# A change to a kernel

A Trainium2 kernel in raw Bass. Each change is traced through the code before it is run; then its result is given, and at the end why.

## The inputs

The reference program's inputs, by name, type and shape:

~~~text
x: float32 [128, 64, 128]
adj: float32 [128, 64, 64]
L0_gnn_W1: float32 [128, 64]
L0_gnn_b1: float32 [128]
L0_gnn_W2: float32 [128, 128]
L0_gnn_b2: float32 [128]
L0_gnn_Wa: float32 [128, 128]
L0_gnn_Wd1: float32 [128, 128]
L0_gnn_bd1: float32 [128]
L0_gnn_Wd2: float32 [128, 128]
L0_gnn_bd2: float32 [128]
L1_gnn_W: float32 [128, 128]
L1_gnn_b_lin: float32 [128]
L1_gnn_att_w1: float32 [128, 256]
L1_gnn_att_b1: float32 [128]
L1_gnn_att_w2: float32 [1, 128]
L1_gnn_att_b2: float32 [1]
L1_gnn_mlp_w1: float32 [128, 256]
L1_gnn_mlp_b1: float32 [128]
L1_gnn_mlp_w2: float32 [128, 128]
L1_gnn_mlp_b2: float32 [128]
L2_gnn_W: float32 [128, 128]
L2_gnn_b: float32 [128]
L3_gnn_W_msg: float32 [256, 128]
L3_gnn_W_upd: float32 [256, 128]
~~~

## The kernel

This version passes the check below. Parts that the changes do not touch are left out, as marked.

~~~python
from contextlib import ExitStack
import concourse.bass as bass
import numpy as np
from concourse import mybir
F32 = mybir.dt.float32
I32 = mybir.dt.int32
ALU = mybir.AluOpType
ACT = mybir.ActivationFunctionType
AX = mybir.AxisListType.X
P = 128
GRAPHS, NODES = 128, 64
NG = 64
CUTOFF = 5.0
TILES = GRAPHS // 2
PAIRS = NODES * NODES
BANK = 512
GT = 8
GROUPS = TILES // GT
GB = GT * P // BANK
CHAINS = 8 // (2 * GB)
LN2 = float(np.log(2.0))
OFFSETS = np.linspace(0.0, CUTOFF, NG, dtype=np.float32)
COEFF = float(np.float32(-0.5) / ((OFFSETS[1] - OFFSETS[0]) * (OFFSETS[1] - OFFSETS[0])))
EXP_CAP = 2.0 ** 60
MIN_NORM = 1e-15
MAX_NORM = 1.0 - 0.004
ONE_LESS = 1.0 - 1e-7
SMALL_SQ = 1.0 / 64
LN_EPS = 1e-5
class Chain:
    def __init__(self, nc, sem, name):
        self.nc, self.sem, self.done = nc, sem(name), 0
        self.signals = {kind: sem(name + "_" + kind) for kind in ("load", "late", "store", "side")}
        self.signalled = {kind: 0 for kind in self.signals}
        self.first = []
        self.steps, self.per_turn = None, None
    def put(self, engine, emit, kind=None, at=0, first=None):
        at += self.done
        for s, count in [(self.sem, at)] * bool(at) + [(self.signals[k], n) for k, n in first]:
            engine.wait_ge(s, count)
        if kind is None:
            emit().then_inc(self.sem, 1)
        else:
            emit(self.signals[kind])
    def step(self, engine, emit):
        first, self.first = self.first, []
        if self.steps is None:
            self.put(engine, emit, first=first)
            self.done += 1
        else:
            self.steps.append((engine, emit, None, self.count, first))
            self.count += 1
    def beside(self, kind, engine, emit, signals):
        if self.steps is None:
            self.put(engine, emit, kind, first=self.first)
        else:
            self.steps.append((engine, emit, kind, self.count, self.first))
        self.signalled[kind] += signals
    def side(self, engine, emit, after=False):
        kept = self.first
        if after:
            self.through("side")
        self.beside("side", engine, lambda s: emit().then_inc(s, 1), 1)
        self.first = kept
    def transfer(self, kind, pairs):
        self.beside(kind, self.nc.sync, lambda s: [self.nc.sync.dma_start(dst, src).then_inc(s, 16)
                                                   for dst, src in pairs], 16 * len(pairs))
    def through(self, kind):
        self.first = self.first + [(kind, self.signalled[kind])]
    def write(self, body, turn, n):
        before = dict(self.signalled)
        self.steps, self.count = [], 0
        body(turn, n)
        steps, self.steps = self.steps, None
        self.per_turn = {kind: self.signalled[kind] - before[kind] for kind in before}
        self.signalled = before
        return steps
def loop_together(turns, chains, body):
    for turn in range(turns):
        lists = [c.write(body, turn, n) for n, c in enumerate(chains)]
        for steps in zip(*lists):
            for c, (engine, emit, kind, at, first) in zip(chains, steps):
                c.put(engine, emit, kind, at, first)
        for c in chains:
            c.done += c.count
            for kind in c.signalled:
                c.signalled[kind] += c.per_turn[kind]
def build(nc, t, out):
    V, A, PE, GP, SP = nc.vector, nc.scalar, nc.tensor, nc.gpsimd, nc.sync
    ctx = ExitStack()
    with ctx:
        def sem(name):
            return ctx.enter_context(nc.semaphore(name))
        def sb(name, shape, dt=F32, where=ctx):
            return where.enter_context(nc.sbuf_tensor(name, shape, dt))
        def dram(name, shape):
            return nc.dram_tensor(name, shape, F32, kind="Internal").ap()
        PS = ctx.enter_context(nc.psum_tensor("PS", [P, 8, BANK], F32))
        def tiles(ap):
            return ap.rearrange("(t p) d -> p t d", p=P)
        x_in = tiles(t["x"].rearrange("b n d -> (b n) d"))
        x_out = tiles(out.rearrange("b n d -> (b n) d"))
        adj_pairs = t["adj"].rearrange("b i j -> b (i j)")
        adj_rows = tiles(t["adj"].rearrange("b i j -> (b i) j"))
        adjT_rows = tiles(t["adjT"].rearrange("b j i -> (b j) i"))
        adj_sq = dram("adj_sq", [GRAPHS, PAIRS])
        x1_d = dram("x1_d", [GRAPHS * NODES, P])
        h_d = dram("h_d", [GRAPHS * NODES, P])
        hw_d = dram("hw_d", [GRAPHS * NODES, P])
        hs_d = dram("hs_d", [GRAPHS * NODES, P])
        att_d = dram("att_d", [GRAPHS * NODES, NODES])
        chains = [Chain(nc, sem, f"chain_{n}") for n in range(CHAINS)]
        cur = [chains[0], 0]
        def v(emit): cur[0].step(V, emit)
        def a(emit): cur[0].step(A, emit)
        def pe(emit): cur[0].step(PE, emit)
        def gp(emit): cur[0].step(GP, emit)
        def together(body):
            def one(turn, n):
                cur[0], cur[1] = chains[n], n
                body(turn * CHAINS + n, n)
            loop_together(GROUPS // CHAINS, chains, one)
            cur[0], cur[1] = chains[0], 0
            for c in chains:
                c.through("side")
                if c.signalled["store"]:
                    c.through("store")
                c.step(SP, lambda: SP.nop())
        def load(pairs):
            cur[0].transfer("load", pairs)
            cur[0].through("load")
        def store(pairs): cur[0].transfer("store", pairs)
        def stored(): cur[0].through("store")
        def beside(): cur[0].through("side")
        def const(name, shape):
            return sb(name, shape)
        W = {n: const("w_" + n, [P, P]) for n in
             ("WaT", "W2T", "Wd1T", "Wd2T", "WT", "Wm1LT", "Wm1RT", "Wm2T", "Wg", "Wmsg_s", "Wmsg_r", "Wub", "WsT", "WrT")}
# ... lines 139 to 141 left out
        w2sel = const("w2sel", [P, 64])
        cols = {n: const("c_" + n, [P, 1]) for n in
                ("b1", "b2", "b2l", "bd1", "bd1l", "att_b1", "mlp_b1", "att_w2", "att_b2", "off", "hb2")}
        rows = {n: const("r_" + n, [P, P]) for n in ("bd2", "hb", "mlp_b2", "L2_b")}
        ident = const("ident", [P, P])
        ones = const("ones", [P, NODES])
        big = sb("big", [P, TILES * P + NODES])
# ... lines 149 to 158 left out
        gp(lambda: GP.memset(ones[:], 1.0))
        gp(lambda: GP.memset(big[:, TILES * P:], 0.0))
        gp(lambda: GP.memset(w2sel[:], 0.0))
        gp(lambda: GP.iota(off_i[0:NG, :], [[0, 1]], base=0, channel_multiplier=1))
        gp(lambda: GP.iota(off_i[NG:P, :], [[0, 1]], base=0, channel_multiplier=1))
        def column(ap):
            return ap.rearrange("(p o) -> p o", o=1)
        def across(ap):
            return ap.rearrange("(o n) -> o n", o=1).broadcast_to([P, ap.shape[0]])
        load([
            (W["WaT"][:], t["WaT"]), (W["W2T"][:], t["W2T"]), (W["Wd1T"][:], t["Wd1T"]),
# ... lines 170 to 175 left out
            (W1two[0:NG, :], t["W1T"]), (W1two[NG:P, :], t["W1T"]),
            (cols["b1"][:], column(t["L0_gnn_b1"])), (cols["b2"][:], column(t["L0_gnn_b2"])),
            (cols["bd1"][:], column(t["L0_gnn_bd1"])), (cols["att_b1"][:], column(t["L1_gnn_att_b1"])),
            (cols["mlp_b1"][:], column(t["L1_gnn_mlp_b1"])),
            (cols["att_w2"][:], t["L1_gnn_att_w2"].rearrange("o p -> p o")),
            (cols["att_b2"][:], across(t["L1_gnn_att_b2"])),
            (rows["bd2"][:], across(t["L0_gnn_bd2"])), (rows["hb"][:], across(t["L1_gnn_b_lin"])),
            (rows["mlp_b2"][:], across(t["L1_gnn_mlp_b2"])), (rows["L2_b"][:], across(t["L2_gnn_b"])),
        ])
        early = ExitStack()
        ad = sb("ad", [P, PAIRS], where=early)
        chains[0].transfer("late", [(ad[:], adj_pairs)])
        v(lambda: V.tensor_copy(w2sel[:, 32:33], cols["att_w2"][:]))
        v(lambda: V.tensor_copy(cols["off"][:], off_i[:]))
        v(lambda: V.tensor_scalar(cols["off"][:], cols["off"][:], -CUTOFF, 1.0 / (NG - 1), ALU.mult, ALU.mult))
        v(lambda: V.tensor_scalar(cols["bd1l"][:], cols["bd1"][:], -LN2, None, ALU.add))
        v(lambda: V.tensor_scalar(cols["att_b2"][:], cols["att_b2"][:], 0.5, None, ALU.mult))
        pe(lambda: PE.transpose(PS[:, 0, 0:P], W["Wmsg_s"][:], ident[:]))
        pe(lambda: PE.transpose(PS[:, 1, 0:P], W["Wmsg_r"][:], ident[:]))
        v(lambda: V.tensor_copy(W["WsT"][:], PS[:, 0, 0:P]))
        v(lambda: V.tensor_copy(W["WrT"][:], PS[:, 1, 0:P]))
        v(lambda: V.memset(tmpc[:], -LN2))
        pe(lambda: PE.matmul(PS[:, 2, 0:8], W["W2T"][:], tmpc[:], start=True, stop=True))
        v(lambda: V.tensor_tensor(cols["b2l"][:], cols["b2"][:], PS[:, 2, 0:1], ALU.add))
        pe(lambda: PE.matmul(PS[:, 0, 0:P], W["WsT"][:], W["Wub"][:], start=True, stop=True))
        pe(lambda: PE.matmul(PS[:, 1, 0:P], W["WrT"][:], W["Wub"][:], start=True, stop=True))
        v(lambda: V.tensor_copy(W3[:, 0:P], PS[:, 0, 0:P]))
        v(lambda: V.tensor_copy(W3[:, 2 * P:3 * P], PS[:, 1, 0:P]))
        def ts(o, i, s1, op0, s2=None, op1=None):
            if op1 is None:
                v(lambda: V.tensor_scalar(o, i, s1, None, op0))
            else:
                v(lambda: V.tensor_scalar(o, i, s1, s2, op0, op1))
        def tt(o, x, y, op):
            v(lambda: V.tensor_tensor(o, x, y, op))
        def stt(o, x, s, y, op0, op1):
            v(lambda: V.scalar_tensor_tensor(o, x, s, y, op0, op1))
        def recip(o, i):
            v(lambda: V.reciprocal(o, i))
        def act(o, i, f, scale=1.0, bias=0.0):
            a(lambda: A.activation(o, i, f, bias=bias, scale=scale))
        def rsum(o, i):
            v(lambda: V.tensor_reduce(o, i, AX, ALU.add))
        def series(o, q):
            ts(o, q, 1.0 / 11, ALU.mult)
            for d in (9, 7, 5, 3):
                stt(o, o, 1.0 / d, q, ALU.add, ALU.mult)
            ts(o, o, 1.0, ALU.add)
        def artanh_over(o, q, z, ratio, m, w):
            act(w, ratio, ACT.Ln)
            ts(m, z, 0.1, ALU.max)
            recip(m, m)
            stt(w, w, 0.5, m, ALU.mult, ALU.mult)
            series(o, q)
            tt(w, w, o, ALU.subtract)
            ts(m, q, SMALL_SQ, ALU.is_ge)
            tt(w, w, m, ALU.mult)
            tt(o, o, w, ALU.add)
        def artanh(o, z, q, ratio, m, w):
            ts(m, z, -1.0, ALU.mult, 1.0, ALU.add)
            recip(m, m)
            stt(ratio, z, 1.0, m, ALU.add, ALU.mult)
            tt(q, z, z, ALU.mult)
            artanh_over(o, q, z, ratio, m, w)
            tt(o, o, z, ALU.mult)
# ... lines 241 to 256 left out
        def bc(col):
            return col.unsqueeze(2).broadcast_to([P, GT, P])
        def brow(row):
            return row[:].unsqueeze(1).broadcast_to([P, GT, P])
        def flat(buf):
            return buf[:].rearrange("p t d -> p (t d)")
        def S(n):
            return smalls[cur[1]][:, n, :]
        def place(n, width=P):
            first = (2 * cur[1] + n) * GB
            return PS[:, first:first + GB * width // P, :].rearrange("p b (t d) -> p (b t) d", d=width)
        def columns(n):
            return place(n).rearrange("p t d -> p (t d)")
        def norm_relu(X, XC, SQ, H, extra=None, read_beside=False):
            rsum(S(0), X[:])
            ts(S(0), S(0), 1.0 / P, ALU.mult)
# ... lines 273 to 281 left out
            stt(H[:], XC[:], 0.0, bc(S(1)), ALU.max, ALU.mult)
        def turn_tiles(SRC, n, DST, beside=False):
            to = place(n)
            def go():
                for k in range(GT):
                    last = PE.transpose(to[:, k, :], SRC[:, k, :], ident[:])
                return last
# ... lines 289 to 294 left out
            act(flat(DST), columns(n), ACT.Copy)
        def wide(at, parts, beside=False):
            to = columns(at)
            def go():
                for c in range(GB):
                    for n, (w, cols_of) in enumerate(parts):
                        last = PE.matmul(to[:, c * BANK:(c + 1) * BANK], w, cols_of(c),
                                         start=n == 0, stop=n == len(parts) - 1)
                return last
            if beside:
                cur[0].side(PE, go, after=True)
            else:
                pe(go)
        def half(buf):
            return lambda c: flat(buf)[:, c * BANK:(c + 1) * BANK]
        def per_tile(n, lhs, rhs, width=P):
            region = place(n, width)
            def go():
                for k in range(GT):
                    last = PE.matmul(region[:, k, :], lhs(k), rhs(k), start=True, stop=True)
                return last
            pe(go)
            return region
        def ssp(o, i, bias, bias_l):
            act(o, i, ACT.Exp, bias=bias)
            ts(o, o, EXP_CAP, ALU.min)
            act(o, o, ACT.Ln, scale=0.5, bias=half_col[:])
            stt(o, i, bias_l, o, ALU.add, ALU.max)
        v(lambda: V.memset(half_col[:], 0.5))
        def squares(o, X, SQ):
            act(SQ[:], X[:], ACT.Square)
            rsum(o, SQ[:])
        def side(o, x, y, op):
            cur[0].side(GP, lambda: GP.tensor_tensor(o, x, y, op))
        def buffers(names, tag, where, width=P):
            return [[sb(f"{n}{tag}{c}", [P, GT, width], where=where) for n in names] for c in range(CHAINS)]
        with ExitStack() as c1:
            bufs = buffers(("X", "XC", "SQ", "H", "HT"), "1", c1)
            def prepare(g, n):
                X, XC, SQ, H, HT = bufs[n]
                load([(X[:], x_in[:, bass.ds(g * GT, GT), :])])
                norm_relu(X, XC, SQ, H, read_beside=True)
                turn_tiles(H, 0, HT, beside=True)
                wide(1, [(W["WaT"][:], half(HT))], beside=True)
                rf, sums = rfT[:, bass.ds(g * (GT * P), GT * P)], columns(1)
                cur[0].side(A, lambda: A.activation(rf, sums, ACT.Copy), after=True)
            for c in chains:
                c.side(SP, lambda: SP.nop())
            for c in chains[1:]:
                c.step(SP, lambda: SP.nop())
            together(prepare)
        early.close()
        nc.all_engine_barrier()
        yT = sb("yT", [P, TILES * P])
        with ExitStack() as c2:
            filter_stage(nc, c2, PS, adj_pairs, adj_sq, rfT, yT, W1two, W["W2T"], cols)
        nc.all_engine_barrier()
        U = big[:, 0:TILES * NODES].rearrange("p (t j) -> p t j", j=NODES)
        VT = big[:, TILES * NODES:2 * TILES * NODES].rearrange("p (t j) -> p t j", j=NODES)
        VP = sb("VP", [P, TILES, NODES])
        with ExitStack() as c3:
            bufs = buffers(("X", "XC", "SQ", "H", "HT", "MX"), "3", c3)
            pair_bufs = buffers(("y2", "a1", "den", "n1", "q", "z", "m", "w", "T", "oy"), "q", c3, NODES)
            def between(g, n):
                X, XC, SQ, H, HT, MX = bufs[n]
                y2, a1, den, n1, q, z, m, w, T, oy = (x[:] for x in pair_bufs[n])
                nodes = bass.ds(g * GT, GT)
                stored()
                cur[0].transfer("late", [(X[:], x_in[:, nodes, :])])
                to = columns(0)
                pe(lambda: [PE.matmul(to[:, c * BANK:(c + 1) * BANK], W["Wd1T"][:],
                                      yT[:, bass.ds(g * (GT * P) + c * BANK, BANK)],
                                      start=True, stop=True) for c in range(GB)][-1])
                ssp(flat(HT), columns(0), cols["bd1"][:], cols["bd1l"][:])
                cur[0].through("late")
                side(X[:], X[:], brow(rows["bd2"]), ALU.add)
                y3 = per_tile(1, lambda k: HT[:, k, :], lambda k: W["Wd2T"][:])
                beside()
                tt(X[:], y3, X[:], ALU.add)
                store([(tiles(x1_d)[:, nodes, :], X[:])])
                norm_relu(X, XC, SQ, H)
                side(SQ[:], H[:], H[:], ALU.mult)
                turn_tiles(H, 0, HT)
# ... lines 378 to 380 left out
                rsum(S(2), SQ[:])
                side(XC[:], MX[:], brow(rows["hb"]), ALU.mult)
                squares(S(3), MX, SQ)
                act(S(5), S(2), ACT.Sqrt)
# ... lines 385 to 418 left out
                tt(H[:], H[:], bc(S(19)), ALU.mult)
                turn_tiles(H, 0, HT, beside=True)
                squares(S(20), H, SQ)
                x2, x2_1 = S(20), S(21)
                v(lambda: V.tensor_copy(x2_all[:, nodes], x2))
                ts(x2_1, x2, -1.0, ALU.mult, 1.0, ALU.add)
                ts(S(22), x2, -2.0, ALU.mult, 1.0, ALU.add)
# ... lines 426 to 433 left out
                series(S(25), S(24))
                tt(S(25), S(25), S(23), ALU.mult)
                tt(S(25), S(25), x2_1, ALU.mult)
                cs = S(25)
                v(lambda: V.tensor_copy(cs_all[:, nodes], cs))
                beside()
                r = per_tile(0, lambda k: HT[:, k, :], lambda k: WrlT[:], 2 * P)
                act(XC[:], r[:, :, 0:P], ACT.Copy)
                tt(SQ[:], r[:, :, P:2 * P], bc(cs), ALU.mult)
                store([(tiles(h_d)[:, nodes, :], H[:]), (tiles(hw_d)[:, nodes, :], XC[:]),
                       (tiles(hs_d)[:, nodes, :], SQ[:])])
                act(MX[:], HT[:], ACT.Square)
                first = 2 * GB * cur[1]
                def dots():
                    for k in range(GT):
                        for b in range(2):
                            ri = slice(b * NODES, (b + 1) * NODES)
                            cj = slice(k * NODES, (k + 1) * NODES)
                            PE.matmul(PS[ri, first, cj], HT[:, k, ri], HT[:, k, ri], start=True, stop=True)
                            last = PE.matmul(PS[ri, first + 1, cj], ones[:], MX[:, k, ri], start=True, stop=True)
                    return last
                pe(dots)
                G = PS[:, first, 0:GT * NODES].rearrange("p (t j) -> p t j", j=NODES)
                Y2 = PS[:, first + 1, 0:GT * NODES].rearrange("p (t j) -> p t j", j=NODES)
                def of_i(col):
                    return col.unsqueeze(2).broadcast_to([P, GT, NODES])
                act(y2, Y2, ACT.Copy)
                side(den, y2, of_i(x2), ALU.mult)
# ... lines 462 to 482 left out
                tt(T, T, a1, ALU.mult)
                beside()
                tt(VT[:, nodes, :], oy, T, ALU.mult)
                tt(m, T, of_i(x2_1), ALU.mult)
                tt(VP[:, nodes, :], m, of_i(x2_1), ALU.mult)
                stt(U[:, nodes, :], m, -1.0, n1, ALU.mult, ALU.mult)
            together(between)
        nc.all_engine_barrier()
        with ExitStack() as c4:
            attend_stage(nc, c4, PS, hw_d, hs_d, att_d, big, w2sel, cols)
        nc.all_engine_barrier()
        with ExitStack() as c5:
            bufs = buffers(("X", "XC", "SQ", "H", "ST", "UU", "AV", "AB", "ABT"), "5", c5)
            pair_bufs = buffers(("at", "am"), "p", c5, NODES)
            for c in range(CHAINS):
                for buf in bufs[c][-3:]:
                    v(lambda buf=buf: V.memset(buf[:], 0.0))
            nc.all_engine_barrier()
            def two_blocks(buf):
                return [(slice(0, NODES), buf[0:NODES, :, 0:NODES]), (slice(NODES, P), buf[NODES:P, :, NODES:P])]
            def finish(g, n):
                X, XC, SQ, H, ST, UU, AV, AB, ABT = bufs[n]
                at, am = pair_bufs[n]
                nodes = bass.ds(g * GT, GT)
                cur[0].transfer("load", [(at[:], tiles(att_d)[:, nodes, :]), (am[:], adj_rows[:, nodes, :]),
                                         (H[:], tiles(h_d)[:, nodes, :])])
                stored()
                cur[0].transfer("late", [(X[:], tiles(x1_d)[:, nodes, :])]
                                + [(blk, adj_rows[r, nodes, :]) for r, blk in two_blocks(AB)]
                                + [(blk, adjT_rows[r, nodes, :]) for r, blk in two_blocks(ABT)])
                cur[0].through("load")
                ts(at[:], at[:], 0.5, ALU.mult, 0.5, ALU.add)
                side(UU[:], H[:], bc(cs_all[:, nodes]), ALU.mult)
                turn_tiles(UU, 1, SQ, beside=True)
                tt(am[:], am[:], at[:], ALU.mult)
                tt(at[:], am[:], U[:, nodes, :], ALU.mult)
# ... lines 519 to 621 left out
CHUNK = 1024
QUARTERS = PAIRS // CHUNK
N_CHUNKS = TILES * 2 * QUARTERS
HALF = PAIRS // 2
H_BUFS, GATE_BUFS, PR_BUFS = 6, 3, 2
POSTS_BEHIND = 4
POSTS_AFTER = (1, 2, 3, 2)
SQUARES_AFTER = (0, 1)
GAUSS_AFTER = 2
G_BUFS = 3
def filter_stage(nc, own, PS, adj_pairs, adj_sq, rfT, yT, W1two, W2T, cols):
    V, A, PE, GP, SP = nc.vector, nc.scalar, nc.tensor, nc.gpsimd, nc.sync
    def sem(name):
        return own.enter_context(nc.semaphore(name))
    def sb(name, shape):
        return own.enter_context(nc.sbuf_tensor(name, shape, F32))
    G = [sb(f"f_gauss{n}", [P, PAIRS]) for n in range(G_BUFS)]
    A2 = [[sb(f"f_sq{h}{b}", [P, HALF]) for b in range(2)] for h in range(2)]
    H = [sb(f"f_h{n}", [P, CHUNK]) for n in range(H_BUFS)]
    GATE = [sb(f"f_gate{n}", [P, CHUNK]) for n in range(GATE_BUFS)]
    PR = [sb(f"f_prod{n}", [P, CHUNK]) for n in range(PR_BUFS)]
# ... lines 643 to 646 left out
    def place(c):
        return c // 8, (c % 8) // 2, c % 2
    def pre(b):
        return PS[:, 2 * b:2 * b + 2, :].rearrange("p b n -> p (b n)")
    def post(c):
        return PS[:, 4 + 2 * (c % 2):6 + 2 * (c % 2), :].rearrange("p b n -> p (b n)")
    def sp_program():
        def load_adj(tile):
            if tile >= G_BUFS:
                SP.wait_ge(s_pre, (tile - G_BUFS + 1) * 8)
            for b in range(2):
                SP.dma_start(G[tile % G_BUFS][b * NG:(b + 1) * NG, :],
                             adj_pairs[2 * tile + b:2 * tile + b + 1, :].broadcast_to([NG, PAIRS])
                             ).then_inc(s_adj[tile % G_BUFS], 16)
        def load_squares(tile, h, b):
            if tile >= 1:
                SP.wait_ge(s_gate, (tile - 1) * 8 + 4 * h + 2 + b + 1)
            row = adj_sq[2 * tile + b:2 * tile + b + 1, h * HALF:(h + 1) * HALF]
            SP.dma_start(A2[h][b][:], row.broadcast_to([P, HALF])).then_inc(s_sq[h][b], 16)
        load_adj(0)
        load_adj(1)
        for tile in range(TILES):
            for h in range(2):
                for b in range(2):
                    load_squares(tile, h, b)
                if h == 0 and tile + 2 < TILES:
                    load_adj(tile + 2)
    def act_program():
        def half_of(tile, h):
            return G[tile % G_BUFS][:, h * HALF:(h + 1) * HALF]
        def squares(tile, h):
            if h == 0:
                A.wait_ge(s_adj[tile % G_BUFS], (tile // G_BUFS + 1) * 32)
            A.activation(half_of(tile, h), half_of(tile, h), ACT.Square, bias=cols["off"][:]).then_inc(s_diff, 1)
        def gauss(tile):
            for h in range(2):
                A.wait_ge(s_diff, 2 * tile + h + 1)
                A.activation(half_of(tile, h), half_of(tile, h), ACT.Exp, scale=COEFF).then_inc(s_gauss, 1)
        for h in range(2):
            squares(0, h)
        gauss(0)
        for c in range(N_CHUNKS):
            tile, q, b = place(c)
            A.wait_ge(s_pre, c + 1)
            if c >= H_BUFS:
                A.wait_ge(s_post, c - H_BUFS + 1)
            A.activation(H[c % H_BUFS][:], pre(b), ACT.Softplus, bias=cols["b1"][:]).then_inc(s_ssp, 1)
            if b == 1 and tile + 1 < TILES:
                if q in SQUARES_AFTER:
                    squares(tile + 1, SQUARES_AFTER.index(q))
                if q == GAUSS_AFTER:
                    gauss(tile + 1)
    def pe_program():
        def filters(tile, q):
            PE.wait_ge(s_gauss, 2 * tile + q // 2 + 1)
            if tile or q:
                PE.wait_ge(s_ssp, tile * 8 + 2 * q)
            for n in range(2):
                for b in range(2):
                    r = slice(b * NG, (b + 1) * NG)
                    last = PE.matmul(PS[:, 2 * b + n, :], W1two[r, :],
                                     G[tile % G_BUFS][r, q * CHUNK + n * BANK:q * CHUNK + (n + 1) * BANK],
                                     start=True, stop=True)
                    if n == 1:
                        last.then_inc(s_pre, 1)
        def messages(c):
            PE.wait_ge(s_ssp, c + 1)
            if c >= 2:
                PE.wait_ge(s_prod, c - 1)
            for n in range(2):
                last = PE.matmul(PS[:, 4 + 2 * (c % 2) + n, :], W2T[:], H[c % H_BUFS][:, n * BANK:(n + 1) * BANK],
                                 start=True, stop=True)
            last.then_inc(s_post, 1)
        c = -POSTS_BEHIND
        for tile in range(TILES):
            for q in range(QUARTERS):
                filters(tile, q)
                for _ in range(POSTS_AFTER[q]):
                    if c >= 0:
                        messages(c)
                    c += 1
        while c < N_CHUNKS:
            messages(c)
            c += 1
    def by_pair(ap):
        return ap.rearrange("p (i j) -> p i j", j=NODES)
    def gp_program():
        for c in range(N_CHUNKS):
            tile, q, b = place(c)
            h = q // 2
            GP.wait_ge(s_sq[h][b], (tile + 1) * 16)
            if c >= GATE_BUFS:
                GP.wait_ge(s_prod, c - GATE_BUFS + 1)
            node = tile * P + b * NODES
            rf = rfT[:, node:node + NODES].unsqueeze(1).broadcast_to([P, CHUNK // NODES, NODES])
            squares = A2[h][b][:, (q % 2) * CHUNK:(q % 2 + 1) * CHUNK]
            GP.tensor_tensor(by_pair(GATE[c % GATE_BUFS][:]), rf, by_pair(squares), ALU.mult).then_inc(s_gate, 1)
    def dve_program():
        def total(c):
            tile, q, b = place(c)
            first = tile * P + b * NODES + q * (CHUNK // NODES)
            V.wait_ge(s_prod, c + 1)
            V.tensor_reduce(yT[:, first:first + CHUNK // NODES], by_pair(PR[c % PR_BUFS][:]), AX,
                            ALU.add).then_inc(s_sum, 1)
        for c in range(N_CHUNKS):
            V.wait_ge(s_post, c + 1)
            V.wait_ge(s_gate, c + 1)
            if c >= PR_BUFS:
                V.wait_ge(s_sum, c - PR_BUFS + 1)
            V.scalar_tensor_tensor(PR[c % PR_BUFS][:], post(c), cols["b2l"][:], GATE[c % GATE_BUFS][:],
                                   ALU.add, ALU.mult).then_inc(s_prod, 1)
            if c:
                total(c - 1)
        total(N_CHUNKS - 1)
    sp_program()
    act_program()
    pe_program()
    gp_program()
    dve_program()
DT = 8
DOT_GROUPS = TILES // DT
def attend_stage(nc, own, PS, hw_d, hs_d, att_d, uv, w2sel, cols):
    V, A, PE, GP, SP = nc.vector, nc.scalar, nc.tensor, nc.gpsimd, nc.sync
    def sem(name):
        return own.enter_context(nc.semaphore(name))
    def sb(name, shape):
        return own.enter_context(nc.sbuf_tensor(name, shape, F32))
    Q = [sb(f"a_q{b}", [P, PAIRS]) for b in range(2)]
    QV, QU = sb("a_qv", [P, PAIRS]), sb("a_qu", [P, PAIRS])
    ST = [sb(f"a_w{b}", [P, P]) for b in range(2)]
    SI = [sb(f"a_silu{n}", [P, CHUNK]) for n in range(2)]
    ATT = sb("a_att", [P, BANK])
    VS, US = sb("a_vs", [P, NODES]), sb("a_us", [P, NODES])
    Z = 7
    att_out = att_d.rearrange("(g m q i) j -> g q m (i j)", g=DOT_GROUPS, q=4, i=BANK // NODES)
    s_w = [sem(f"s_w{b}") for b in range(2)]
    s_ones, s_v, s_u, s_q = sem("s_ones"), sem("s_v"), sem("s_u"), sem("s_q")
    s_vs, s_us = sem("s_vs"), sem("s_us")
    s_first, s_silu, s_dot = sem("s_first"), sem("s_silu"), sem("s_dot")
    s_tanh, s_out = sem("s_tanh"), sem("s_out")
    def rows_of(b):
        return slice(b * NODES, (b + 1) * NODES)
    def before(engine, s, count):
        if count > 0:
            engine.wait_ge(s, count)
    def by_pair(ap):
        return ap.rearrange("p (i j) -> p i j", j=NODES)
    square = [NODES, NODES, NODES]
    def sp_program():
        for tile in range(TILES):
            for b in range(2):
                before(SP, s_first, (tile - 1) * 8 + 4 * b + 4)
                row = slice(tile * P + b * NODES, tile * P + (b + 1) * NODES)
                SP.dma_start(ST[b][rows_of(b), :], hw_d[row, :]).then_inc(s_w[b], 16)
                SP.dma_start(ST[b][rows_of(1 - b), :], hs_d[row, :]).then_inc(s_w[b], 16)
    def gp_program():
        for b in range(2):
            GP.memset(Q[b][rows_of(1 - b), :], 1.0).then_inc(s_ones, 1)
        GP.wait_ge(s_ones, 2)
        for b in range(2):
            o = by_pair(Q[b][rows_of(1 - b), :])
            GP.affine_select(out=o, in_=o, compare_op=ALU.is_equal, fill=0.0, base=0,
                             pattern=[[-1, NODES], [0, NODES]], channel_multiplier=1).then_inc(s_ones, 1)
        for tile in range(TILES):
            for b in range(2):
                r = rows_of(b)
                before(GP, s_q, (tile - 1) * 2 + b + 1)
                GP.wait_ge(s_vs, tile * 2 + b + 1)
                GP.affine_select(out=by_pair(QV[r, :]), in_=VS[r, :].unsqueeze(2).broadcast_to(square),
                                 compare_op=ALU.is_equal, fill=0.0, base=0,
                                 pattern=[[0, NODES], [-1, NODES]], channel_multiplier=1).then_inc(s_v, 1)
                GP.wait_ge(s_us, tile * 2 + b + 1)
                GP.affine_select(out=by_pair(QU[r, :]), in_=US[r, :].unsqueeze(1).broadcast_to(square),
                                 compare_op=ALU.is_equal, fill=0.0, base=0,
                                 pattern=[[-1, NODES], [0, NODES]], channel_multiplier=1).then_inc(s_u, 1)
    def dve_program():
        def copy_uv(tile, b):
            r = rows_of(b)
            v, u = (TILES + tile) * NODES, tile * NODES
            V.tensor_copy(VS[r, :], uv[r, v:v + NODES]).then_inc(s_vs, 1)
            V.tensor_copy(US[r, :], uv[r, u:u + NODES]).then_inc(s_us, 1)
        for b in range(2):
            copy_uv(0, b)
        for tile in range(TILES):
            for b in range(2):
                r = rows_of(b)
                V.wait_ge(s_v, tile * 2 + b + 1)
                V.wait_ge(s_u, tile * 2 + b + 1)
                if tile + 1 < TILES:
                    copy_uv(tile + 1, b)
                before(V, s_first, (tile - 1) * 8 + 4 * b + 4)
                V.tensor_tensor(Q[b][r, :], QV[r, :], QU[r, :], ALU.add).then_inc(s_q, 1)
    def pe_program():
        def first(n):
            tile, b, c = n // 8, (n // 4) % 2, n % 4
            if c == 0:
                PE.wait_ge(s_q, tile * 2 + b + 1)
                PE.wait_ge(s_w[b], (tile + 1) * 32)
            before(PE, s_silu, n - 1)
            for m in range(2):
                last = PE.matmul(PS[:, 2 * (n % 2) + m, :], ST[b][:],
                                 Q[b][:, c * CHUNK + m * BANK:c * CHUNK + (m + 1) * BANK], start=True, stop=True)
            last.then_inc(s_first, 1)
        def dot(n):
            tile, b, c = n // 8, (n // 4) % 2, n % 4
            group, tl = tile // DT, tile % DT
            head = tl == 0 and b == 0 and c < 2
            if head and c == 0:
                before(PE, s_tanh, group)
            PE.wait_ge(s_silu, n + 1)
            for m in range(2):
                q, lane = (2 * c + m) % 4, 4 * tl + 2 * b + (2 * c + m) // 4
                last = PE.matmul(PS[32 * q:32 * q + 32, Z, :], w2sel[:, 32 - lane:64 - lane],
                                 SI[n % 2][:, m * BANK:(m + 1) * BANK], start=head, stop=True,
                                 skip_group_check=True)
            last.then_inc(s_dot, 1)
        PE.wait_ge(s_ones, 4)
        n_all = TILES * 8
        for n in range(n_all):
            first(n)
            if n:
                dot(n - 1)
        dot(n_all - 1)
    def act_program():
        for n in range(TILES * 8):
            A.wait_ge(s_first, n + 1)
            before(A, s_dot, n - 1)
            pre = PS[:, 2 * (n % 2):2 * (n % 2) + 2, :].rearrange("p b n -> p (b n)")
            A.activation(SI[n % 2][:], pre, ACT.Silu, bias=cols["att_b1"][:]).then_inc(s_silu, 1)
            if n % (8 * DT) == 8 * DT - 1:
                g = n // (8 * DT)
                A.wait_ge(s_dot, n + 1)
                before(A, s_out, g * 64)
                A.activation(ATT[:], PS[:, Z, :], ACT.Tanh, scale=0.5, bias=cols["att_b2"][:]).then_inc(s_tanh, 1)
                A.wait_ge(s_tanh, g + 1)
                for q in range(4):
                    A.dma_start(att_out[g:g + 1, q, :, :].rearrange("o m n -> (o m) n"),
                                ATT[32 * q:32 * q + 32, :]).then_inc(s_out, 16)
    sp_program()
    gp_program()
    dve_program()
    pe_program()
    act_program()
    SP.wait_ge(s_out, DOT_GROUPS * 64)
def kernel(**inputs):
    import numpy as _np
    import concourse.bacc as _bacc
    from concourse import mybir as _mybir
    from concourse.bass_utils import run_bass_kernel_spmd as _run
    turned = {"adj": "adjT", "L0_gnn_W1": "W1T", "L0_gnn_W2": "W2T", "L0_gnn_Wa": "WaT", "L0_gnn_Wd1": "Wd1T",
              "L0_gnn_Wd2": "Wd2T", "L1_gnn_W": "WT", "L1_gnn_att_w1": "WattT", "L1_gnn_mlp_w1": "Wm1T",
              "L1_gnn_mlp_w2": "Wm2T"}
    straight = ["x", "adj", "L0_gnn_b1", "L0_gnn_b2", "L0_gnn_bd1", "L0_gnn_bd2", "L1_gnn_b_lin",
                "L1_gnn_att_b1", "L1_gnn_att_w2", "L1_gnn_att_b2", "L1_gnn_mlp_b1", "L1_gnn_mlp_b2",
                "L2_gnn_W", "L2_gnn_b", "L3_gnn_W_msg", "L3_gnn_W_upd"]
    arrays = {n: _np.ascontiguousarray(inputs[n]) for n in straight}
    for n, name in turned.items():
        arrays[name] = _np.ascontiguousarray(_np.swapaxes(_np.asarray(inputs[n]), -1, -2))
    nc = _bacc.Bacc("TRN2", target_bir_lowering=False, num_devices=1)
    t = {n: nc.dram_tensor("in_" + n, a.shape, _mybir.dt.from_np(a.dtype), kind="ExternalInput").ap()
         for n, a in arrays.items()}
    out = nc.dram_tensor("out_x", arrays["x"].shape, _mybir.dt.float32, kind="ExternalOutput").ap()
    build(nc, t, out)
    r = _run(nc, [{"in_" + n: a for n, a in arrays.items()}], core_ids=[0])
    return r.results[0]["out_x"]
~~~

## The check

Each version is built for the chip and then run in the instruction-level simulator with its race detector on. The run must end, and the outputs must be finite and agree with the reference within bounds. A version can fail by a data race, a semaphore race, a deadlock, NaN or inf, wrong values, a read of memory that it has not written, or a refusal by the build. The simulator fills memory that was never written with NaN and refuses most reads of bytes that still belong to an earlier tile.

## Change 1, to the kernel above

~~~diff
--- before.py
+++ after.py
@@ -14,6 +14,8 @@
 TILES = GRAPHS // 2
 PAIRS = NODES * NODES
 BANK = 512
+BLOCK = 16
+BLOCKS = NODES // BLOCK
 GT = 8
 GROUPS = TILES // GT
 GB = GT * P // BANK
@@ -107,7 +109,7 @@
         x1_d = dram("x1_d", [GRAPHS * NODES, P])
         h_d = dram("h_d", [GRAPHS * NODES, P])
         hw_d = dram("hw_d", [GRAPHS * NODES, P])
-        hs_d = dram("hs_d", [GRAPHS * NODES, P])
+        own_d = dram("own_d", [GRAPHS, BLOCKS, 2, BLOCK, P])
         att_d = dram("att_d", [GRAPHS * NODES, NODES])
         chains = [Chain(nc, sem, f"chain_{n}") for n in range(CHAINS)]
         cur = [chains[0], 0]
@@ -182,6 +184,9 @@
             (rows["bd2"][:], across(t["L0_gnn_bd2"])), (rows["hb"][:], across(t["L1_gnn_b_lin"])),
             (rows["mlp_b2"][:], across(t["L1_gnn_mlp_b2"])), (rows["L2_b"][:], across(t["L2_gnn_b"])),
         ])
+        jmask, imask = const("jmask", [P, P // 4]), const("imask", [P, BLOCK])
+        v(lambda: V.tensor_reduce(jmask[:], ident[:].rearrange("p (b j) -> p j b", b=4), AX, ALU.add))
+        v(lambda: V.tensor_reduce(imask[:], ident[:].rearrange("p (b i) -> p i b", i=BLOCK), AX, ALU.add))
         early = ExitStack()
         ad = sb("ad", [P, PAIRS], where=early)
         chains[0].transfer("late", [(ad[:], adj_pairs)])
@@ -355,6 +360,8 @@
         with ExitStack() as c3:
             bufs = buffers(("X", "XC", "SQ", "H", "HT", "MX"), "3", c3)
             pair_bufs = buffers(("y2", "a1", "den", "n1", "q", "z", "m", "w", "T", "oy"), "q", c3, NODES)
+            def own_rows(u, b, i):
+                return own_d.rearrange("(t b) i u n d -> b i u n t d", b=2)[b, i, u]
             def between(g, n):
                 X, XC, SQ, H, HT, MX = bufs[n]
                 y2, a1, den, n1, q, z, m, w, T, oy = (x[:] for x in pair_bufs[n])
@@ -440,8 +447,9 @@
                 r = per_tile(0, lambda k: HT[:, k, :], lambda k: WrlT[:], 2 * P)
                 act(XC[:], r[:, :, 0:P], ACT.Copy)
                 tt(SQ[:], r[:, :, P:2 * P], bc(cs), ALU.mult)
-                store([(tiles(h_d)[:, nodes, :], H[:]), (tiles(hw_d)[:, nodes, :], XC[:]),
-                       (tiles(hs_d)[:, nodes, :], SQ[:])])
+                store([(tiles(h_d)[:, nodes, :], H[:]), (tiles(hw_d)[:, nodes, :], XC[:])]
+                      + [(own_rows(u, b, i)[:, nodes, :], buf[b * NODES + i * BLOCK:b * NODES + (i + 1) * BLOCK])
+                         for u, buf in enumerate((XC, SQ)) for b in range(2) for i in range(BLOCKS)])
                 act(MX[:], HT[:], ACT.Square)
                 first = 2 * GB * cur[1]
                 def dots():
@@ -489,7 +497,7 @@
             together(between)
         nc.all_engine_barrier()
         with ExitStack() as c4:
-            attend_stage(nc, c4, PS, hw_d, hs_d, att_d, big, w2sel, cols)
+            attend_stage(nc, c4, PS, hw_d, own_d, att_d, U, VT, jmask, imask, w2sel, cols)
         nc.all_engine_barrier()
         with ExitStack() as c5:
             bufs = buffers(("X", "XC", "SQ", "H", "ST", "UU", "AV", "AB", "ABT"), "5", c5)
@@ -765,129 +773,146 @@
     dve_program()
 DT = 8
 DOT_GROUPS = TILES // DT
-def attend_stage(nc, own, PS, hw_d, hs_d, att_d, uv, w2sel, cols):
+SETS = TILES * 4
+TILE_PAIRS = 2 * PAIRS // 4
+SLOTS, SI_BUFS = 3, 4
+def attend_stage(nc, own, PS, hw_d, own_d, att_d, U, VT, jmask, imask, w2sel, cols):
     V, A, PE, GP, SP = nc.vector, nc.scalar, nc.tensor, nc.gpsimd, nc.sync
     def sem(name):
         return own.enter_context(nc.semaphore(name))
     def sb(name, shape):
         return own.enter_context(nc.sbuf_tensor(name, shape, F32))
-    Q = [sb(f"a_q{b}", [P, PAIRS]) for b in range(2)]
-    QV, QU = sb("a_qv", [P, PAIRS]), sb("a_qu", [P, PAIRS])
-    ST = [sb(f"a_w{b}", [P, P]) for b in range(2)]
-    SI = [sb(f"a_silu{n}", [P, CHUNK]) for n in range(2)]
-    ATT = sb("a_att", [P, BANK])
-    VS, US = sb("a_vs", [P, NODES]), sb("a_us", [P, NODES])
+    HW = [sb(f"a_hw{n}", [P, P]) for n in range(2)]
+    OWN = [sb(f"a_own{n}", [P, 2, P]) for n in range(2)]
+    USRC = sb("a_u", [P, TILES, 2 * NODES])
+    VD = [sb(f"a_vd{n}", [P, TILE_PAIRS]) for n in range(2)]
+    UD = [sb(f"a_ud{n}", [P, TILE_PAIRS]) for n in range(2)]
+    SI = [sb(f"a_silu{n}", [P, CHUNK]) for n in range(SI_BUFS)]
+    ATT = [sb(f"a_att{n}", [P, BANK]) for n in range(2)]
     Z = 7
-    att_out = att_d.rearrange("(g m q i) j -> g q m (i j)", g=DOT_GROUPS, q=4, i=BANK // NODES)
-    s_w = [sem(f"s_w{b}") for b in range(2)]
-    s_ones, s_v, s_u, s_q = sem("s_ones"), sem("s_v"), sem("s_u"), sem("s_q")
-    s_vs, s_us = sem("s_vs"), sem("s_us")
-    s_first, s_silu, s_dot = sem("s_first"), sem("s_silu"), sem("s_dot")
-    s_tanh, s_out = sem("s_tanh"), sem("s_out")
-    def rows_of(b):
-        return slice(b * NODES, (b + 1) * NODES)
+    att_out = att_d.rearrange("(t b i n) (j m) -> b i j t n m", b=2, i=BLOCKS, n=BLOCK, j=2)
+    s_rows, s_ones, s_u = [sem(f"s_rows{n}") for n in range(2)], sem("s_ones"), [sem(f"s_u{n}") for n in range(2)]
+    s_vd, s_ud, s_pair, s_silu, s_dot = sem("s_vd"), sem("s_ud"), sem("s_pair"), sem("s_silu"), sem("s_dot")
+    s_tanh, s_out = sem("s_tanh"), [sem(f"s_out{n}") for n in range(2)]
     def before(engine, s, count):
         if count > 0:
             engine.wait_ge(s, count)
-    def by_pair(ap):
-        return ap.rearrange("p (i j) -> p i j", j=NODES)
-    square = [NODES, NODES, NODES]
+    def block(s, c):
+        return s // 4, c // 2, c % 2, (s + c) % BLOCKS
     def sp_program():
+        def load_u(g):
+            SP.wait_ge(s_ones, g + 1)
+            for b in range(2):
+                for i in range(BLOCKS):
+                    SP.dma_start(USRC[32 * i:32 * i + BLOCK, g * DT:(g + 1) * DT, b * NODES:(b + 1) * NODES],
+                                 U[b * NODES + i * BLOCK:b * NODES + (i + 1) * BLOCK, g * DT:(g + 1) * DT, :]
+                                 ).then_inc(s_u[g % 2], 16)
+        def load_rows(tile):
+            before(SP, s_pair, (tile - 1) * 8)
+            n = tile % 2
+            SP.dma_start(HW[n][:], hw_d[tile * P:(tile + 1) * P, :]).then_inc(s_rows[n], 16)
+            SP.dma_start(OWN[n][:], own_d[2 * tile:2 * tile + 2].rearrange("b i u n d -> (i u n) b d")
+                         ).then_inc(s_rows[n], 16)
+        def store_att(g):
+            SP.wait_ge(s_tanh, g + 1)
+            for c in range(4):
+                for k in range(4):
+                    _, b, j, i = block(k, c)
+                    rows = 32 * c + DT * k
+                    SP.dma_start(att_out[b, i, j, g * DT:(g + 1) * DT],
+                                 ATT[g % 2][rows:rows + DT, :].rearrange("p (n m) -> p n m", m=NODES // 2)
+                                 ).then_inc(s_out[g % 2], 16)
+        load_rows(0)
+        load_u(0)
+        load_rows(1)
         for tile in range(TILES):
-            for b in range(2):
-                before(SP, s_first, (tile - 1) * 8 + 4 * b + 4)
-                row = slice(tile * P + b * NODES, tile * P + (b + 1) * NODES)
-                SP.dma_start(ST[b][rows_of(b), :], hw_d[row, :]).then_inc(s_w[b], 16)
-                SP.dma_start(ST[b][rows_of(1 - b), :], hs_d[row, :]).then_inc(s_w[b], 16)
+            if tile % DT == 0 and tile + DT < TILES:
+                load_u(tile // DT + 1)
+            if tile >= 2:
+                load_rows(tile)
+            if tile % DT == 2 and tile > DT:
+                store_att(tile // DT - 1)
+        store_att(DOT_GROUPS - 1)
     def gp_program():
-        for b in range(2):
-            GP.memset(Q[b][rows_of(1 - b), :], 1.0).then_inc(s_ones, 1)
-        GP.wait_ge(s_ones, 2)
-        for b in range(2):
-            o = by_pair(Q[b][rows_of(1 - b), :])
-            GP.affine_select(out=o, in_=o, compare_op=ALU.is_equal, fill=0.0, base=0,
-                             pattern=[[-1, NODES], [0, NODES]], channel_multiplier=1).then_inc(s_ones, 1)
+        for g in range(DOT_GROUPS):
+            GP.memset(USRC[:, g * DT:(g + 1) * DT, :], 1.0).then_inc(s_ones, 1)
         for tile in range(TILES):
-            for b in range(2):
-                r = rows_of(b)
-                before(GP, s_q, (tile - 1) * 2 + b + 1)
-                GP.wait_ge(s_vs, tile * 2 + b + 1)
-                GP.affine_select(out=by_pair(QV[r, :]), in_=VS[r, :].unsqueeze(2).broadcast_to(square),
-                                 compare_op=ALU.is_equal, fill=0.0, base=0,
-                                 pattern=[[0, NODES], [-1, NODES]], channel_multiplier=1).then_inc(s_v, 1)
-                GP.wait_ge(s_us, tile * 2 + b + 1)
-                GP.affine_select(out=by_pair(QU[r, :]), in_=US[r, :].unsqueeze(1).broadcast_to(square),
-                                 compare_op=ALU.is_equal, fill=0.0, base=0,
-                                 pattern=[[-1, NODES], [0, NODES]], channel_multiplier=1).then_inc(s_u, 1)
+            n = tile % 2
+            if tile % DT == 0:
+                GP.wait_ge(s_u[tile // DT % 2], (tile // DT // 2 + 1) * 8 * 16)
+            before(GP, s_pair, (tile - 1) * 8)
+            u = USRC[:, tile, :].rearrange("p (b m) -> p b m", b=4).unsqueeze(2).broadcast_to([P, 4, BLOCK, 32])
+            own_i = imask[:].unsqueeze(1).unsqueeze(3).broadcast_to([P, 4, BLOCK, 32])
+            GP.tensor_tensor(UD[n][:].rearrange("p (b i m) -> p b i m", b=4, i=BLOCK), u, own_i, ALU.mult
+                             ).then_inc(s_ud, 1)
     def dve_program():
-        def copy_uv(tile, b):
-            r = rows_of(b)
-            v, u = (TILES + tile) * NODES, tile * NODES
-            V.tensor_copy(VS[r, :], uv[r, v:v + NODES]).then_inc(s_vs, 1)
-            V.tensor_copy(US[r, :], uv[r, u:u + NODES]).then_inc(s_us, 1)
-        for b in range(2):
-            copy_uv(0, b)
         for tile in range(TILES):
-            for b in range(2):
-                r = rows_of(b)
-                V.wait_ge(s_v, tile * 2 + b + 1)
-                V.wait_ge(s_u, tile * 2 + b + 1)
-                if tile + 1 < TILES:
-                    copy_uv(tile + 1, b)
-                before(V, s_first, (tile - 1) * 8 + 4 * b + 4)
-                V.tensor_tensor(Q[b][r, :], QV[r, :], QU[r, :], ALU.add).then_inc(s_q, 1)
+            n = tile % 2
+            before(V, s_pair, (tile - 1) * 8)
+            shape = [P, NODES, 32]
+            V.tensor_tensor(VD[n][:].rearrange("p (i m) -> p i m", m=32),
+                            VT[:, tile, :].unsqueeze(2).broadcast_to(shape),
+                            jmask[:].unsqueeze(1).broadcast_to(shape), ALU.mult).then_inc(s_vd, 1)
     def pe_program():
-        def first(n):
-            tile, b, c = n // 8, (n // 4) % 2, n % 4
-            if c == 0:
-                PE.wait_ge(s_q, tile * 2 + b + 1)
-                PE.wait_ge(s_w[b], (tile + 1) * 32)
-            before(PE, s_silu, n - 1)
-            for m in range(2):
-                last = PE.matmul(PS[:, 2 * (n % 2) + m, :], ST[b][:],
-                                 Q[b][:, c * CHUNK + m * BANK:c * CHUNK + (m + 1) * BANK], start=True, stop=True)
-            last.then_inc(s_first, 1)
-        def dot(n):
-            tile, b, c = n // 8, (n // 4) % 2, n % 4
-            group, tl = tile // DT, tile % DT
-            head = tl == 0 and b == 0 and c < 2
-            if head and c == 0:
+        def bank(s, c):
+            return PS[:, 2 * ((2 * s + c // 2) % SLOTS) + c % 2, :]
+        def inputs(s):
+            n = s // 4 % 2
+            if s % 4 == 0:
+                tile = s // 4
+                PE.wait_ge(s_rows[n], (tile // 2 + 1) * 32)
+                PE.wait_ge(s_vd, tile + 1)
+                PE.wait_ge(s_ud, tile + 1)
+            for c in range(4):
+                tile, b, j, i = block(s, c)
+                r = slice(32 * (2 * b + j), 32 * (2 * b + j) + 32)
+                if c % 2 == 0:
+                    before(PE, s_silu, 2 * s + c // 2 - SLOTS + 1)
+                PE.matmul(bank(s, c), HW[n][r, :], VD[n][r, i * BANK:(i + 1) * BANK], start=True, stop=False)
+            for c in range(4):
+                tile, b, j, i = block(s, c)
+                r = slice(32 * i, 32 * i + 32)
+                last = PE.matmul(bank(s, c), OWN[n][r, b, :], UD[n][r, (2 * b + j) * BANK:(2 * b + j + 1) * BANK],
+                                 start=False, stop=True)
+                if c % 2:
+                    last.then_inc(s_pair, 1)
+        def dots(s):
+            group, lane = s // (4 * DT), s % 4 * DT + s // 4 % DT
+            head = s % (4 * DT) == 0
+            if head:
                 before(PE, s_tanh, group)
-            PE.wait_ge(s_silu, n + 1)
-            for m in range(2):
-                q, lane = (2 * c + m) % 4, 4 * tl + 2 * b + (2 * c + m) // 4
-                last = PE.matmul(PS[32 * q:32 * q + 32, Z, :], w2sel[:, 32 - lane:64 - lane],
-                                 SI[n % 2][:, m * BANK:(m + 1) * BANK], start=head, stop=True,
-                                 skip_group_check=True)
+            PE.wait_ge(s_silu, 2 * s + 2)
+            for c in range(4):
+                last = PE.matmul(PS[32 * c:32 * c + 32, Z, :], w2sel[:, 32 - lane:64 - lane],
+                                 SI[(2 * s + c // 2) % SI_BUFS][:, c % 2 * BANK:(c % 2 + 1) * BANK],
+                                 start=head, stop=True, skip_group_check=True)
             last.then_inc(s_dot, 1)
-        PE.wait_ge(s_ones, 4)
-        n_all = TILES * 8
-        for n in range(n_all):
-            first(n)
-            if n:
-                dot(n - 1)
-        dot(n_all - 1)
+        for s in range(SETS):
+            inputs(s)
+            if s:
+                dots(s - 1)
+        dots(SETS - 1)
     def act_program():
-        for n in range(TILES * 8):
-            A.wait_ge(s_first, n + 1)
-            before(A, s_dot, n - 1)
-            pre = PS[:, 2 * (n % 2):2 * (n % 2) + 2, :].rearrange("p b n -> p (b n)")
-            A.activation(SI[n % 2][:], pre, ACT.Silu, bias=cols["att_b1"][:]).then_inc(s_silu, 1)
-            if n % (8 * DT) == 8 * DT - 1:
-                g = n // (8 * DT)
-                A.wait_ge(s_dot, n + 1)
-                before(A, s_out, g * 64)
-                A.activation(ATT[:], PS[:, Z, :], ACT.Tanh, scale=0.5, bias=cols["att_b2"][:]).then_inc(s_tanh, 1)
-                A.wait_ge(s_tanh, g + 1)
-                for q in range(4):
-                    A.dma_start(att_out[g:g + 1, q, :, :].rearrange("o m n -> (o m) n"),
-                                ATT[32 * q:32 * q + 32, :]).then_inc(s_out, 16)
+        def attention(g):
+            A.wait_ge(s_dot, (g + 1) * 4 * DT)
+            before(A, s_out[g % 2], g // 2 * 16 * 16)
+            A.activation(ATT[g % 2][:], PS[:, Z, :], ACT.Tanh, scale=0.5, bias=cols["att_b2"][:]).then_inc(s_tanh, 1)
+        for p in range(2 * SETS):
+            slot = 2 * (p % SLOTS)
+            A.wait_ge(s_pair, p + 1)
+            before(A, s_dot, (p - SI_BUFS) // 2 + 1)
+            A.activation(SI[p % SI_BUFS][:], PS[:, slot:slot + 2, :].rearrange("p b n -> p (b n)"), ACT.Silu,
+                         bias=cols["att_b1"][:]).then_inc(s_silu, 1)
+            if p % (8 * DT) == 1 and p > 1:
+                attention(p // (8 * DT) - 1)
+        attention(DOT_GROUPS - 1)
     sp_program()
     gp_program()
     dve_program()
     pe_program()
     act_program()
-    SP.wait_ge(s_out, DOT_GROUPS * 64)
+    for n in range(2):
+        SP.wait_ge(s_out[n], DOT_GROUPS // 2 * 16 * 16)
 def kernel(**inputs):
     import numpy as _np
     import concourse.bacc as _bacc
~~~

### Trace

**Step 1. Hunks in order.**
- Constants: adds `BLOCK = 16`, `BLOCKS = 4`.
- DRAM: `hs_d` goes; `own_d` [128, 4, 2, 16, 128] arrives.
- Constants in SBUF: `jmask` [128, 32] and `imask` [128, 16], from two VectorE reductions of `ident`.
- `between`: `own_rows`, and a store of 18 DMAs instead of 3, from `H`, `XC`, `SQ`.
- The call passes `own_d, U, VT, jmask, imask`.
- `attend_stage`: new tiles `HW, OWN, USRC, VD, UD, SI, ATT`, PSUM banks 0-5 in three slots plus Z = 7, semaphores `s_rows, s_ones, s_u, s_vd, s_ud, s_pair, s_silu, s_dot, s_tanh, s_out`, and all five programs rewritten.

**Step 2. Masks.** `"p (b j) -> p j b", b=4` gives [128, 32, 4]; the sum is 1 where p % 32 == j. `i=BLOCK` gives [128, 16, 8]; 1 where p % 16 == i. Does the first reduction wait for the loads? `load` ends in `through("load")`, and the next `step` carries that pair, now on the `jmask` reduction. The "late" transfer then has an empty `first`, but waits `self.sem` at `done`, which includes both reductions. How `ident` is filled is left out; `load` and gp steps are both ordered by the chain. Both masks add 192 bytes, allocated before `early`, so stack order holds.

**Step 3. Store into own_d.** `own_rows(u, b, i)` is [16, 64, 128], cut to [16, 8, 128]; the source `buf[b*64+i*16 : +16]` is [16, 8, 128]. u = 0 is `XC` (hw), u = 1 is `SQ` (hs). Two chains by four turns by 16 cover every element. `transfer` counts 16 * 18, so `stored()` and `c.through("store")` keep full totals. Is the source overwritten early? `XC` and `SQ` were stored at this same point, with `stored()` as the release; later uses lie partly in left-out lines and are unaltered. `through("store")`, the nop and the barrier precede the attend stage.

**Step 4. Space.** New attend tiles: 1 + 2 + 32 + 16 + 16 + 16 + 4 = 87 KiB; old ones about 75.5 KiB. Live beside them: `big` 32.25, `yT` 32, `VP` 16, and roughly 16 of constants. That is near 184 of about 208 KiB. The filter stage grows by only 192 bytes.

**Step 5. What must be computed.** The old `Q` gives pre[i,j] = hw[j]·VT[j,i] + hw[i]·U[i,j] + hs[i]. New `VD[p, i, m]` = VT[p, i] where p % 32 == m. `HW[n][32c:32c+32]` with c = 2b + j holds nodes j*32 + m of graph b, and `VD[r, i*512:(i+1)*512]` is 16 values of i by 32 of m. That is the first term. `OWN` row 32i + 16u + n: `"(i u n) b d"` merges with stride 128, giving [128, 2, 128]. `USRC` rows 32i..32i+15 hold U and rows +16..+31 stay 1.0; `UD` masks by p % 16. Contracting 32 rows gives hw·U + hs. The formula agrees.

**Step 6. Operand legality.** `UD`'s tensor_tensor has patterns [P, 4, 16, 32]: three free dimensions. The Trainium skill gives tensor_tensor three 3-D patterns and takes the partition from a separate count, so this fits. GpSimd touches SBUF only. Matmuls with K = 32 start at partitions 0/32/64/96 on both operands, which the TensorE page allows; each output is 512 fp32, one bank.

**Step 7. PSUM slots.** p = 2s + c//2, slot p % 3. The reuse wait is `s_silu` >= p - 2, meaning silu p - 3 is done. s = 1, c = 2: p = 3, slot 0, wait 1. s = 255, c = 2: p = 511, wait 509. Within a set the slots 2s % 3 and (2s+1) % 3 differ, so four banks are distinct. `start=True` comes first, `start=False` second, on each bank.

**Step 8. Two row tiles in one bank.** Can the second write to bank c overlap the first? First pass: row tile c. Second pass: row tile (s+c) % 4. For s % 4 = 0 it is the same row tile. For s % 4 = 1, second c = 0 uses tile 1, busy until first c = 1 ends; TensorE matmuls start and complete in program order, so first c = 0 has ended. Second c = 3 uses tile 0 but starts after second c = 2, which waited for tile 3, the first writer of its bank. Shifts 2 and 3 wait for still later writers. The rotation in `block` therefore avoids the overlap; how the race detector treats row tiles is not shown.

**Step 9. ACT and dots.** SI[p % 4]: wait `s_dot` >= (p-4)//2 + 1; p = 4 waits 1, p = 5 waits 1, p = 511 waits 254. `dots(s)` waits `s_silu` >= 2s + 2. Lane = 8·(s%4) + tile%8 reaches 31; the slice 32-lane:64-lane puts column 32 at that lane. Head s % 32 == 0 starts each of four quadrants once.

**Step 10. Cycle at a group edge.** PE runs inputs(32), dots(31), inputs(33), dots(32). ACT at p = 65 needs pair 66 and dot 31, then attention(0) needs dot 32, which dots(31) gives. inputs(33) needs silu 65, from p = 64. dots(32) needs `s_tanh` 1, which follows. No cycle. The tail: attention(7) waits 256, met by dots(255).

**Step 11. Loads and releases.** `load_rows(t)`, `VD` and `UD` all wait `s_pair` >= 8(t-1), exactly tile t - 2 finished. PE waits `s_rows[n]` at 32(t//2+1), `s_vd` and `s_ud` at t + 1. Could load_rows(2) help the wait for tile 0? It is issued after `s_pair` 8, past that wait. `s_u[0]`: load_u(0) reaches 128; load_u(2) is issued at tile 8 after `s_pair` 48, past GP's tile 0. GpSimd's own memset to its read is ordered via `s_ones`, SP, `s_u`.

**Step 12. Output.** Rows 32c + 8k + tl match lanes; `att_out[b, i, j, 8 tiles]` is [8, 16, 32], as is the source. Store 0 comes at tile 10, after `s_pair` 72, while `s_tanh` 1 needs only tile 8's start. Stores 0 to 6 land at tiles 10 to 58, store 7 last. `s_out[0]` gives 256 per store; attention(2) waits 256, attention(6) waits 768; the end waits 1024 = 4·256. Every removed wait has a counterpart.

**Step 13. Weighing.** No fault emerged. The riskiest access is the second accumulating matmul into a bank from another row tile; `(s + c) % BLOCKS` with in-order matmuls closes it. Smaller doubts are the left-out lines that might name `hs_d`, and the three-free-dimension GpSimd operand. The forecast is a pass.

Verdict before the run: it passes the check (chance of passing: 82 in 100).

### Result

The version failed with a data race.

~~~text
PsumBankConflict: PSUM bank conflict (core 0): PE WRITE(PS) and the earlier PE WRITE(PS) both use PSUM bank 4, partitions 0-31, and nothing orders them: the earlier instruction is PE instruction #2734 and engine PE is only synchronized with PE instructions through #2731. PSUM collision: two Tensor Engine matmuls from different row tiles (stationary operands at SBUF partitions 0 and 32, tiling mode 32x128) write the same PSUM bank quadrant (partitions 0-127 and 0-127) without ordering. The PE array runs different row tiles of one tiling mode concurrently; on trn2 this is NRT error 1004 (PSUM_COLLISION) at 4 or more fp32 columns per matmul and silently wrong sums at 1-2 columns.
Prior Instruction I-15269 :  PE Matmult out=[dt.float32@PS_set+2048:[[4096, 128], [1, 512]]] in=[dt.float32@a_vd0_set+512:[[2048, 32], [1, 512]], dt.float32@a_hw0_set:[[128, 32], [1, 128]]] start_tensor_calc=True stop_tensor_calc=False tile_size=(32, 128) tile_position=(0, 0) 
Current Instruction I-15274 :  PE Matmult out=[dt.float32@PS_set+2048:[[4096, 128], [1, 512]]] in=[dt.float32@a_ud0_set+65536:[[2048, 32], [1, 512]], dt.float32@a_own0_set+8192:[[256, 32], [1, 128]]] start_tensor_calc=False stop_tensor_calc=True tile_size=(32, 128) tile_position=(32, 0) 
~~~

## Trying a fix

The message names two unordered writes to PSUM bank 4. `PS_set+2048` is 4 * 512, so bank 4. The earlier one reads `a_vd0_set+512` at row tile (0, 0): `s` = 1, `c` = 0, `i` = 1. The current one reads `a_ud0_set+65536`, 32 * 2048, at (32, 0): the second loop, same `s` and `c`. `(s + c) % BLOCKS` puts the halves of one sum on different row tiles whenever `s % 4` is not 0. Between the loops PE waits only on `s_silu` for reused slots, which reaches back to the previous set (#2731), not to #2734. Issue order is no ordering between two writes from different row tiles of one tiling mode to the same PSUM bank quadrant. The change's split into `start=True` and `start=False` loops on different row tiles set it off. A completion wait is needed; one between the loops serves all four banks and keeps the rotation.

~~~diff
--- before.py
+++ after.py
@@ -795,4 +795,5 @@
     s_vd, s_ud, s_pair, s_silu, s_dot = sem("s_vd"), sem("s_ud"), sem("s_pair"), sem("s_silu"), sem("s_dot")
     s_tanh, s_out = sem("s_tanh"), [sem(f"s_out{n}") for n in range(2)]
+    s_half = sem("s_half")
     def before(engine, s, count):
         if count > 0:
@@ -869,5 +870,7 @@
                 if c % 2 == 0:
                     before(PE, s_silu, 2 * s + c // 2 - SLOTS + 1)
-                PE.matmul(bank(s, c), HW[n][r, :], VD[n][r, i * BANK:(i + 1) * BANK], start=True, stop=False)
+                last = PE.matmul(bank(s, c), HW[n][r, :], VD[n][r, i * BANK:(i + 1) * BANK], start=True, stop=False)
+            last.then_inc(s_half, 1)
+            PE.wait_ge(s_half, s + 1)
             for c in range(4):
                 tile, b, j, i = block(s, c)
~~~

The increment sits on the set's fourth first-pass matmul; matmuls complete in program order, so count `s + 1` covers all four `start=True` writes before any `start=False` write. PE waits only on its own earlier work, so no cycle arises. Slot reuse already passes through `s_silu`, and the dots stay on one row tile. The risks are a detector that credits only the incrementing matmul, though #2731 reads as a prefix, and a later fault hidden so far. Chance of passing: 88 in 100.

The patched version passed the check.

The pass confirms that `s_half` orders the two loops' writes; the patched version was not run on a chip. The cause's "Between the loops PE waits only on `s_silu`" is misplaced: that wait stands inside the first loop, and none stood between the loops. The patch cures the fault and keeps the rotation. It gives up any overlap of the loops, also where `s % 4` is 0 and no wait was needed.

## Why change 1 failed

The deciding rule is in the Trainium skill's PSUM page: different row tiles may not write one bank at the same time, and software must order them. Before the change each matmul of `attend_stage` used all 128 rows (`ST[b][:]`, `w2sel`), so these lines had no row tiles.

Error 1004 was measured there for overlapping writes of this kind. Here three matmuls stand between, one of them on row tile 32. Whether that separates the writes on a chip is not run.

The trace in hindsight. Step 8 went wrong. It reached the right pair, s % 4 = 1 and second c = 0, then closed it with "TensorE matmuls start and complete in program order, so first c = 0 has ended". Ordered starts and ends do not exclude overlap: the Trainium skill's TensorE page shows row tiles starting about 4 ns apart and running together. That tile 1 stays "busy until first c = 1 ends" was assumed, and nothing in the code waits for that. The same step says that the detector's handling "is not shown", yet step 13 calls the access closed by the rotation and in-order matmuls, which is false for the same reason.

The printed code was enough: HW rows 32(2b + j) against OWN rows 32i, with no wait for the earlier matmul's completion between them. The deciding steps 5 and 7, on the formula and the slots, hold.

To carry over. When a change splits a contraction over row tiles of the array and their matmuls write one PSUM bank, accumulating or not, compare the row tiles of every writer of that bank. If they differ, in one tiling mode and on the same PSUM bank quadrant, require a semaphore wait that covers the earlier write's completion or an explicit drain, or give each row tile its own bank, because TensorE queue order does not exclude overlap between row tiles.
